# Choosing which score rounds hand their spare columns to the Pool engine, and where the Vector engine prepares them

A Trainium2 kernel in raw Bass, reviewed for correctness before it was run.

## The reference

~~~python
import numpy as np
import jax
import jax.numpy as jnp
def _softmax(x, axis=-1):
    return jax.nn.softmax(x, axis=axis)
def _gelu(x):
    return jax.nn.gelu(x, approximate=True)
def _silu(x):
    return jax.nn.silu(x)
def _sigmoid(x):
    return jax.nn.sigmoid(x)
def _layernorm(x, axis=-1, eps=1e-05):
    m = jnp.mean(x, axis=axis, keepdims=True)
    v = jnp.var(x, axis=axis, keepdims=True)
    return (x - m) / jnp.sqrt(v + eps)
def _scatter_add(tgt, idx, src, axis=0):
    return tgt.at[idx].add(src)
def _segment_sum(src, seg, n):
    return jax.ops.segment_sum(src, seg, n)
kernel_name = 'mk_adaln_d1_jaxref_r4_1a3681'
def setup_inputs(seed: int=0):
    np.random.seed(seed)
    _w = jnp.asarray
    def _L0_attn_setup():
        import jax, jax.numpy as jnp
        import numpy as np
        DIM = 256
        NUM_HEADS = 16
        DIM_HEAD = DIM // NUM_HEADS
        NORM = DIM_HEAD ** (-0.5)
        key = jax.random.key(seed)
        k0, k1, k2, k3 = jax.random.split(key, 4)
        B, N = (2, 512)
        x = jax.random.normal(k0, (B, N, DIM), dtype=jnp.float32)
        Wq = jax.random.normal(k1, (NUM_HEADS, DIM_HEAD, DIM_HEAD), dtype=jnp.float32) * DIM_HEAD ** (-0.5)
        Wp = jax.random.normal(k2, (DIM, DIM), dtype=jnp.float32) * DIM ** (-0.5)
        bp = jax.random.normal(k3, (DIM,), dtype=jnp.float32) * 0.01
        return {'x': x, 'Wq': Wq, 'Wp': Wp, 'bp': bp}
    _L0_attn_in = _L0_attn_setup()
    def _L0_ffn_setup():
        import jax, jax.numpy as jnp
        import numpy as np
        B, S, H, F, G = (8, 512, 256, 1024, 128)
        EPS = 1e-05
        def _dequant(q, scales, g):
            K, N = q.shape
            w = (q.astype(jnp.float32) - 128.0).reshape(K // g, g, N) * scales[:, None, :]
            return w.reshape(K, N)
        key = jax.random.key(seed)
        ks = jax.random.split(key, 8)
        x = jax.random.normal(ks[0], (B, S, H), dtype=jnp.float32)
        ln_gamma = jnp.ones((H,), jnp.float32)
        ln_beta = jnp.zeros((H,), jnp.float32)
        fc1_q = jax.random.randint(ks[1], (H, F), 0, 64, dtype=jnp.int32)
        fc2_q = jax.random.randint(ks[2], (F, H), 0, 64, dtype=jnp.int32)
        fc1_scales = jax.random.uniform(ks[3], (H // G, F), jnp.float32) * 0.02 + 0.001
        fc2_scales = jax.random.uniform(ks[4], (F // G, H), jnp.float32) * 0.02 + 0.001
        fc1_bias = jax.random.normal(ks[5], (F,), jnp.float32) * 0.02
        fc2_bias = jax.random.normal(ks[6], (H,), jnp.float32) * 0.02
        return {'x': x, 'ln_gamma': ln_gamma, 'ln_beta': ln_beta, 'fc1_q': fc1_q, 'fc1_scales': fc1_scales, 'fc1_bias': fc1_bias, 'fc2_q': fc2_q, 'fc2_scales': fc2_scales, 'fc2_bias': fc2_bias}
    _L0_ffn_in = _L0_ffn_setup()
    _L0_c = _w((lambda *s: np.random.randn(*s).astype(np.float32) * 0.05)(1, 256))
    _L0_wmod = _w((lambda *s: np.random.randn(*s).astype(np.float32) * 0.05)(256, 6 * 256) * 256 ** (-0.5))
    _d = {'L0_attn_x': _L0_attn_in['x'], 'L0_attn_Wq': _L0_attn_in['Wq'], 'L0_attn_Wp': _L0_attn_in['Wp'], 'L0_attn_bp': _L0_attn_in['bp'], 'L0_ffn_ln_gamma': _L0_ffn_in['ln_gamma'], 'L0_ffn_ln_beta': _L0_ffn_in['ln_beta'], 'L0_ffn_fc1_q': _L0_ffn_in['fc1_q'], 'L0_ffn_fc1_scales': _L0_ffn_in['fc1_scales'], 'L0_ffn_fc1_bias': _L0_ffn_in['fc1_bias'], 'L0_ffn_fc2_q': _L0_ffn_in['fc2_q'], 'L0_ffn_fc2_scales': _L0_ffn_in['fc2_scales'], 'L0_ffn_fc2_bias': _L0_ffn_in['fc2_bias'], 'L0_c': _L0_c, 'L0_wmod': _L0_wmod}
    _x0 = _d['L0_attn_x']
    _d['L0_attn_x'] = jax.random.normal(jax.random.fold_in(jax.random.key(seed), 1), (1, 4096, 256), dtype=_x0.dtype)
    del _x0
    return _d
def reference(L0_attn_x, L0_attn_Wq, L0_attn_Wp, L0_attn_bp, L0_ffn_ln_gamma, L0_ffn_ln_beta, L0_ffn_fc1_q, L0_ffn_fc1_scales, L0_ffn_fc1_bias, L0_ffn_fc2_q, L0_ffn_fc2_scales, L0_ffn_fc2_bias, L0_c, L0_wmod):
    def _L0_attn_ref(x, Wq, Wp, bp):
        import jax, jax.numpy as jnp
        import numpy as np
        DIM = 256
        NUM_HEADS = 16
        DIM_HEAD = DIM // NUM_HEADS
        NORM = DIM_HEAD ** (-0.5)
        B, N, D = x.shape
        xh = x.reshape(B, N, NUM_HEADS, DIM_HEAD)
        q = jnp.einsum('bnhd,hed->bnhe', xh, Wq)
        scores = jnp.einsum('bnhe,bmhe->bhnm', q, q)
        scores = scores / NORM
        attn = jax.nn.softmax(scores, axis=-1)
        res = jnp.einsum('bhnm,bmhe->bnhe', attn, q)
        y = res.reshape(B, N, D)
        y = y @ Wp.T + bp
        return y
    def _L0_ffn_ref(x, ln_gamma, ln_beta, fc1_q, fc1_scales, fc1_bias, fc2_q, fc2_scales, fc2_bias):
        import jax, jax.numpy as jnp
        import numpy as np
        B, S, H, F, G = (8, 512, 256, 1024, 128)
        EPS = 1e-05
        def _dequant(q, scales, g):
            K, N = q.shape
            w = (q.astype(jnp.float32) - 128.0).reshape(K // g, g, N) * scales[:, None, :]
            return w.reshape(K, N)
        residual = x
        mu = jnp.mean(x, axis=-1, keepdims=True)
        var = jnp.mean(jnp.square(x - mu), axis=-1, keepdims=True)
        h = (x - mu) * jax.lax.rsqrt(var + EPS) * ln_gamma + ln_beta
        hf = h.reshape(-1, H)
        w1 = _dequant(fc1_q, fc1_scales, G)
        y = hf @ w1 + fc1_bias
        y = jax.nn.silu(y)
        w2 = _dequant(fc2_q, fc2_scales, G)
        z = y @ w2 + fc2_bias
        return residual + 0.5 * z.reshape(residual.shape)
    x = L0_attn_x
    mod = (_silu(L0_c) @ L0_wmod).reshape(L0_c.shape[0], 6, 1, -1)
    sa, ca, ga, sb, cb, gb = (mod[:, 0], mod[:, 1], mod[:, 2], mod[:, 3], mod[:, 4], mod[:, 5])
    ga = (2 * (ga >= 0) - 1) * jnp.maximum(jnp.abs(ga), 0.25)
    gb = (2 * (gb >= 0) - 1) * jnp.maximum(jnp.abs(gb), 0.25)
    h = _layernorm(x, axis=-1) * (1 + ca) + sa
    x = x + ga * _L0_attn_ref(h, L0_attn_Wq, L0_attn_Wp, L0_attn_bp)
    h = _layernorm(x, axis=-1) * (1 + cb) + sb
    x = x + gb * _L0_ffn_ref(h, L0_ffn_ln_gamma, L0_ffn_ln_beta, L0_ffn_fc1_q, L0_ffn_fc1_scales, L0_ffn_fc1_bias, L0_ffn_fc2_q, L0_ffn_fc2_scales, L0_ffn_fc2_bias)
    return x
_drawn_inputs = setup_inputs
def setup_inputs(seed=0):
    import zlib
    import numpy as np
    out = dict(_drawn_inputs(seed))
    spreads = {'L0_ffn_ln_gamma': (1.0, 0.2), 'L0_ffn_ln_beta': (0.0, 0.1)}
    factors = {'L0_attn_bp': 50.467, 'L0_ffn_fc1_bias': 64.0, 'L0_ffn_fc2_bias': 64.0}
    for name, (base, spread) in spreads.items():
        noise = np.random.default_rng([zlib.crc32(name.encode()), seed]).standard_normal(out[name].shape)
        drawn = base * np.exp(spread * noise) if base else spread * noise
        out[name] = jnp.asarray(drawn.astype(out[name].dtype))
    for name, factor in factors.items():
        out[name] = (out[name] * factor).astype(out[name].dtype)
    return out
~~~

## The kernel before

This version passed the check below.

Parts that the change does not touch are left out, as marked.

~~~python
from contextlib import ExitStack
import concourse.bass as bass
from concourse import mybir
F32, F16, BF16, I32 = mybir.dt.float32, mybir.dt.float16, mybir.dt.bfloat16, mybir.dt.int32
ALU = mybir.AluOpType
ACT = mybir.ActivationFunctionType
AX = mybir.AxisListType
P = 128
BANK = 512
N, D = 4096, 256
H, E = 16, 16
F = 1024
EPS = 1e-5
TILES = N // P
HALF = N // 2
DC = D // P
FT = F // P
GT = BANK // P
G = N // BANK
E1 = E + 1
KEEP = E - 2
KAPPA_BITS = 13
KAPPA = float(1 << KAPPA_BITS)
REACH = 120.0
Q_HEADS = 4
Q_GROUPS = H // Q_HEADS
GROUPS = G * Q_GROUPS
STEPS = TILES // 2
PAIRS = STEPS * Q_HEADS
S_RING, P_RING, K_RING = 3, 18, 4
BEHIND = 2
K_STEPS = STEPS // 4
K_PAIRS = K_STEPS * Q_HEADS
FILL_K, FILL_Q, FILL_SHIFT = 16 * 8, 16 * 8, 16 * 2
ROUNDS = -(-GROUPS * PAIRS // S_RING)
FIRST = [-(-gg * PAIRS // S_RING) for gg in range(GROUPS + 1)]
TURN_ATT, PROJECT, TURN_Z2, UP, DOWN, PIECES = 0, 2, 6, 8, 24, 40
PARTS = [(0, 2), (2, 4)]
LAST_STORES = [(0, 2), (2, 3), (3, 4)]
def places(gg):
    length = FIRST[gg + 1] - FIRST[gg]
    ahead = S_RING * FIRST[gg] - gg * PAIRS
    rounds = [1] + list(range(4 if ahead == 2 else 3, length, 2))
    return rounds if length == 22 else rounds[:-1]
def units(gg):
    spans, done = [], 0
    for r in range(FIRST[gg + 1] - FIRST[gg]):
        more = 0 if r < 2 else 1 if r in places(gg) else 2
        spans.append((done, done + more))
        done += more
    return spans
def plan():
    pieces, tanhs, hiddens = {}, {}, {}
    for c in range(1, G):
        free = [FIRST[c * Q_GROUPS + g] + r for g in range(Q_GROUPS) for r in places(c * Q_GROUPS + g)]
        normed = FIRST[c * Q_GROUPS] + 20
        free = free[:TURN_Z2] + [at for at in free[TURN_Z2:] if at > normed]
        more, s = PIECES - len(free), 0
        for at in range(FIRST[c * Q_GROUPS], FIRST[(c + 1) * Q_GROUPS]):
            extra = at in tanhs and at not in free and more > 0
            if at in free or extra:
                pieces[at] = (c - 1, s)
                if UP <= s < DOWN and (s - UP) % DC == DC - 1:
                    tanhs[at + 1] = hiddens[at + 2] = (c - 1, (s - UP) // DC)
                s, more = s + 1, more - extra
        assert s == PIECES
    return pieces, tanhs, hiddens
PIECE_IN, TANH_IN, HIDDEN_IN = plan()
SPARE = 128
DIRECT = 2 * BANK - SPARE
LOG2E = 1.4426950408889634
LOWEST = -118.0
ROUNDER = 1.5 * 2.0 ** 23
CENTRE, OFFSET, TRIM = 0.399430805450, 12.935136697, 0.9999978775
SLOPE, RISE = 4.245251170, 6.124500483
LEAD_BITS = float((127 - 7) * 2 ** 23 + 1887232)
def weighed_in(n):
    gg, p = divmod(n, PAIRS)
    for r, (begin, end) in enumerate(units(gg)):
        if begin <= 2 * (p // Q_HEADS) < end:
            return FIRST[gg] + r
    return FIRST[gg + 1]
def in_norms(at):
    gg = max(g for g in range(GROUPS) if FIRST[g] <= at)
    return gg >= Q_GROUPS and gg % Q_GROUPS == 0 and 12 <= at - FIRST[gg] <= 20
SPARE_PAIRS = [(at, at + 1) for at in range(BEHIND, ROUNDS - 2, 2)
               if weighed_in(S_RING * at + 2) >= at + 2 and not in_norms(at + 1 - BEHIND)]
SPARE_ROUNDS = [at for pair in SPARE_PAIRS for at in pair]
MOMENTS_IN = {FIRST[Q_GROUPS * c] + r: (2 * (c - 1) + i, i) for c in range(1, G) for i, r in enumerate((13, 19))}
def pairs_to(n):
    return sum(S_RING * at + 2 <= n for at, _ in SPARE_PAIRS)
def spares_to(at):
    return sum(spare <= at for spare in SPARE_ROUNDS)
def exps_with(n):
    at, i = divmod(n, S_RING)
    return 2 * at + 1 + i // 2
class Scope:
    def __init__(self, ctx, nc, stage):
        self.nc, self.stage, self.stack = nc, stage, ctx.enter_context(ExitStack())
    def take(self, name, words):
        return self.stack.enter_context(self.nc.sbuf_tensor(f"{self.stage}_{name}", [P, words], F32))[:, :]
    def banks(self, name, n):
        return self.stack.enter_context(self.nc.psum_tensor(f"{self.stage}_{name}", [P, n, BANK], F32))[:, :, :]
    def close(self):
        self.stack.close()
def wait(eng, semaphore, value):
    if value > 0:
        eng.wait_ge(semaphore, value)
def keep_running(pe, bank, operand, times):
    for _ in range(times):
        pe.matmul(bank, operand, operand, start=True, stop=True)
def adaln_layer(nc, x, wq_t, wp_t, bp, gamma, beta, fc1_q, fc1_s, fc1_b, fc2_q, fc2_s, fc2_b,
                c_in, wmod, eye, out):
    ctx = ExitStack()
    def sb(name, shape, dt=F32):
        return ctx.enter_context(nc.sbuf_tensor(name, shape, dt))
    def sem(name):
        return ctx.enter_context(nc.semaphore(name))
    with ctx:
        parts_dram = nc.dram_tensor("parts_dram", [2, D, N], F16, kind="Internal").ap()
        shift_dram = nc.dram_tensor("shift_dram", [2, H, N], F16, kind="Internal").ap()
        ident = sb("ident", [P, P])
        values = sb("values", [P, TILES, H, E1])
        keys = sb("keys", [P, K_RING, Q_HEADS, K_STEPS * P], F16)
        asks = sb("asks", [P, H, BANK], F16)
        w1 = sb("w1", [P, DC, F])
        w2 = sb("w2", [P, FT, D])
        wp = sb("wp", [P, DC, D])
        mod = sb("mod", [P, 4, D])
        mod_col = sb("mod_col", [P, 4])
        bp_ga = sb("bp_ga", [P, D])
# ... lines 132 to 143 left out
        double_gain, exp_scale, exp2_scale = gains[:, 0:1], gains[:, 1:2], gains[:, 2:3]
        base = sb("base", [P, GT, D])[:, :, :]
        shift_parts = base.rearrange("p t d -> p (t d)").bitcast(F16).rearrange("p (s b n) -> p s b n", s=2, b=2)
        a = Scope(ctx, nc, "start")
        wmod_sb = a.take("wmod_sb", DC * 6 * D).rearrange("p (k m) -> p k m", k=DC)
# ... lines 149 to 223 left out
        def first_shifts(eng, half):
            for part in range(2):
                row = 64 * half + 62 + part
                eng.dma_start(asks[row:row + 1, :, :], shift_parts[0:H, part, 0, :]).then_inc(shift0_in, 16)
        def load_asks(eng, c, group):
            heads = slice(group * Q_HEADS, (group + 1) * Q_HEADS)
            of_head = parts_dram[:, heads.start * E:heads.stop * E, c * BANK:(c + 1) * BANK].rearrange("s (h e) n -> s e h n", e=E)
            for b in range(2):
                rows = asks[64 * b:64 * b + 64, heads, :]
                eng.dma_start(rows[0:E], of_head[0]).then_inc(q_in[group], 16)
                eng.dma_start(rows[E:2 * E], of_head[1]).then_inc(q_in[group], 16)
                eng.dma_start(rows[2 * E:3 * E], of_head[0]).then_inc(q_in[group], 16)
                eng.dma_start(rows[3 * E:3 * E + KEEP], of_head[1, 0:KEEP]).then_inc(q_in[group], 16)
        def load_shifts(eng, c, group):
            heads = slice(group * Q_HEADS, (group + 1) * Q_HEADS)
            for b in range(2):
                eng.dma_start(asks[64 * b + 62:64 * b + 64, heads, :],
                              shift_dram[:, heads, c * BANK:(c + 1) * BANK]).then_inc(q_in[group], 16)
        FILL_MAX = 16 * 6
        def load_fall(eng, head, slot):
            rows = bass.ds(head * E, E)
            def put(stack, first, parts, src):
                dst = stack[first * E:(first + parts) * E, bass.ds(slot, 1), :].rearrange("s a n -> s (a n)")
                eng.dma_start(dst, src).then_inc(max_stacks, 16)
# ... lines 248 to 255 left out
        with nc.Block() as block:
# ... lines 257 to 301 left out
            def _(pool):
# ... lines 303 to 306 left out
                for g in range(G):
# ... lines 308 to 316 left out
                    pool.wait_ge(mean_done, g)
                    wait(pool, z_turned, g - 1)
                    for t in range(GT):
                        tile = g * GT + t
# ... lines 321 to 325 left out
            def _(act):
# ... lines 327 to 331 left out
                def to_features(g):
                    act.wait_ge(z_turned, g + 1)
                    wait(act, q_tok_mm, g - 1)
                    for k in range(DC):
                        last = act.activation(h_feat[:, g % 2, k, :], ps_turn[:, k, :], ACT.Identity,
# ... lines 337 to 342 left out
                for g in range(G):
                    act.wait_ge(q_feat_mm, g + 1)
                    wait(act, parts_stored[g % 2], (g // 2) * (16 * DC))
                    act.activation(q_parts[:, g % 2, 0, :], ps_qf.rearrange("p k n -> p (k n)"), ACT.Copy, scale=double_gain)\
                       .then_inc(part_hi, 1)
                    if g + 1 < G:
                        to_features(g + 1)
                    act.wait_ge(part_hi, g + 1)
                    wait(act, norm_mm, g)
                    act.activation(squares.rearrange("p k n -> p (k n)"), q_parts[:, g % 2, 0, :], ACT.Square).then_inc(sq_ready, 1)
                    act.wait_ge(q_tok_mm, g + 1)
# ... lines 354 to 365 left out
            def _(pe):
# ... lines 367 to 376 left out
                def turn(g):
                    pe.wait_ge(z_ready, g) if g else pe.wait_ge(z0_ready, 1)
                    wait(pe, h_ready, g)
                    for k in range(DC):
                        for t in range(GT):
                            last = pe.transpose(ps_turn[:, k, t * P:(t + 1) * P], z_tok[:, g % 2, t, k * P:(k + 1) * P], ident[:, :])
                    last.then_inc(z_turned, 1)
                def norms(g):
                    pe.wait_ge(sq_ready, g + 1)
                    q, b = g % 4, g // 4
# ... lines 387 to 397 left out
                for g in range(G):
                    pe.wait_ge(h_ready, g + 1)
                    wait(pe, part_lo, g)
                    for k in range(DC):
                        last = pe.matmul(ps_qf[:, k, :], wq_diag[:, k, :], h_feat[:, g % 2, k, :], start=True, stop=True)
# ... lines 403 to 405 left out
                    if g:
                        norms(g - 1)
                    pe.wait_ge(gains_ready, 1) if g == 0 else pe.wait_ge(v_copied, g)
                    for t in range(GT):
                        for k in range(DC):
# ... lines 411 to 452 left out
            def _(dve):
# ... lines 454 to 468 left out
                def split(g):
                    dve.wait_ge(part_hi, g + 1)
                    dve.scalar_tensor_tensor(out=q_parts[:, g % 2, 1, :], in0=ps_qf.rearrange("p k n -> p (k n)"), scalar=double_gain,
                                             in1=q_parts[:, g % 2, 0, :], op0=ALU.mult, op1=ALU.subtract).then_inc(part_lo, 1)
                def half_tops(b):
                    dve.wait_ge(norm_mm, 4 * b + 4)
# ... lines 475 to 571 left out
                for b in range(2):
# ... lines 573 to 577 left out
                    dve.wait_ge(hi_ready, b + 1)
                    dve.tensor_tensor(shift_parts[:, 1, b, :], shift[:, b, :], shift_parts[:, 0, b, :], ALU.subtract).then_inc(shift_split, 1)
        a.close()
        a = Scope(ctx, nc, "attend")
# ... lines 582 to 612 left out
        def wide(v):
            return v.unsqueeze(1).broadcast_to([P, GT, D])
        def place(n, pairs=1):
            first = 2 * (n % P_RING)
            return probs[:, first:first + 2 * pairs, :]
        def flat(n, lo, hi):
            first = 2 * (n % P_RING)
            return probs[:, first:first + 2, :].rearrange("p s n -> p (s n)")[:, lo:hi]
        def spare_of(at):
            rounds = P_RING // S_RING
            by_round = probs.rearrange("p (a i b) n -> p a i (b n)", i=S_RING, b=2)
            return by_round[:, at % rounds:at % rounds + 2, S_RING - 1, DIRECT:2 * BANK]
        def place_free(eng, n):
            if n >= P_RING:
                eng.wait_ge(steps_done, (n - P_RING) // Q_HEADS + 1)
        def load_x(eng, o):
            eng.dma_start(x_now, x_v[:, o * GT:(o + 1) * GT, :]).then_inc(xn_in, 16)
        def store_y(eng, o, lo, hi):
            eng.dma_start(out_v[:, o * GT + lo:o * GT + hi, :], base[:, lo:hi, :]).then_inc(y_stored, 16)
        with nc.Block() as block:
            @block.sync
# ... lines 634 to 679 left out
            def _(pool):
# ... lines 681 to 686 left out
                def exps(k, at):
                    cols = spare_of(at)
                    wait(pool, spare_done, k)
                    pool.wait_ge(spare_in, k + 1)
                    pool.tensor_tensor(square, spare_part, spare_part, ALU.mult)
                    pool.tensor_scalar(second, spare_part, SLOPE, RISE, ALU.mult, ALU.add)
                    pool.tensor_scalar(bits.bitcast(I32), spare_whole, 2.0 ** 23, LEAD_BITS, ALU.mult, ALU.add).then_inc(spare_step, 1)
                    pool.wait_ge(spare_step, 3 * k + 1)
                    pool.tensor_tensor(second, second, square, ALU.add)
                    pool.tensor_scalar(cols, square, OFFSET, TRIM, ALU.add, ALU.mult).then_inc(spare_step, 1)
                    pool.wait_ge(spare_step, 3 * k + 2)
                    pool.tensor_tensor(second, second, cols, ALU.mult).then_inc(spare_step, 1)
                    pool.wait_ge(spare_step, 3 * k + 3)
                    pool.tensor_tensor(cols, second, bits, ALU.mult).then_inc(spare_done, 1)
                pool.memset(minus_half, -0.5).then_inc(tail_halves, 1)
# ... lines 702 to 739 left out
            def _(pe):
                pe.wait_ge(kappa_in, 16 * 8)
                pe.wait_ge(shift0_in, 16 * 4)
                def scores(n):
# ... lines 744 to 750 left out
                    if p == 0:
                        pe.wait_ge(q_in[group], FILL_Q + (FILL_Q + FILL_SHIFT) * c)
                    if n >= S_RING:
                        pe.wait_ge(copied, n // S_RING) if i == 2 else pe.wait_ge(exps_done, exps_with(n - S_RING))
                        if i == 2 and n // S_RING - 1 in SPARE_ROUNDS:
                            pe.wait_ge(spare_t, spares_to(n // S_RING - 1))
                    for b in range(2):
                        rows, col = slice(64 * b, 64 * b + 64), (j % K_STEPS) * P
# ... lines 759 to 761 left out
                def weigh(gg, unit):
                    j, b = divmod(unit, 2)
                    if unit == 0:
                        pe.wait_ge(sums_cleared, 1) if gg == 0 else pe.wait_ge(group_done, gg)
                    if b == 0:
                        last_pair = gg * PAIRS + Q_HEADS * j + Q_HEADS - 1
# ... lines 768 to 805 left out
                def out_piece(o, s):
                    if TURN_ATT <= s < TURN_ATT + DC:
                        k = s - TURN_ATT
                        if k == 0:
                            wait(pe, y_ready, 2 * o)
                            pe.wait_ge(group_done, Q_GROUPS * o + 2)
                        else:
                            pe.wait_ge(af_ready, 2 * o + 1)
                            pe.wait_ge(group_done, Q_GROUPS * o + 4)
                        turn_att(o, k, ps_out)
                    elif PROJECT <= s < PROJECT + GT:
# ... lines 817 to 823 left out
                    elif TURN_Z2 <= s < TURN_Z2 + DC:
                        k = s - TURN_Z2
                        pe.wait_ge(z2_ready, o + 1) if k == 0 else pe.wait_ge(fi_ready, 2 * o + 1)
                        turn_z2(k, ps_out)
                    elif UP <= s < UP + DC * FT:
# ... lines 829 to 863 left out
                o = G - 1
                pe.wait_ge(copied, ROUNDS - 1)
                pe.wait_ge(group_done, Q_GROUPS * o + 2)
                turn_att(o, 0, ps_scores[:, 4, :])
                for unit in range(units(GROUPS - 1)[-1][1], 2 * STEPS):
# ... lines 869 to 871 left out
                for t in range(3):
                    project(t, projected[t], [0])
                for part, (lo, hi) in enumerate(PARTS):
                    pe.wait_ge(sums_copied, GROUPS + part)
                    turn(half_sums[part], lambda t: sums_sb[:, t * P:(t + 1) * P], range(lo, hi)).then_inc(sums_turned, 1)
                for part, (lo, hi) in enumerate(PARTS):
                    pe.wait_ge(group_done, GROUPS + part)
                    turn(half_att[part], lambda t: att[:, t, P:2 * P], range(lo, hi)).then_inc(att_turned, 1)
# ... lines 880 to 886 left out
                def turn_part(part):
                    lo, hi = PARTS[part]
                    pe.wait_ge(z2_ready, o + part + 1)
                    for k in range(DC):
                        wait(pe, tail_in, DC * part - DC + k + 1 if part else 0)
                        for t in range(lo, hi):
                            col = (t - lo) * P
                            last = by_columns(turned_k[k][:, col:col + P], z2[:, t, k * P:(k + 1) * P], ident[:, :], True, True)
                        last.then_inc(tail_turned, 1)
                turn_part(0)
                for part, (lo, hi) in enumerate(PARTS):
                    cols, width = slice(lo * P, hi * P), (hi - lo) * P
                    for f in range(FT):
                        wait(pe, tail_hidden, FT * part + f - 2)
                        for k in range(DC):
                            if f == 0:
# ... lines 903 to 910 left out
                            if t == lo:
                                pe.wait_ge(tail_hidden, FT * part + f + 1)
                            last = by_columns(summed[t], hidden[:, f, t * P:(t + 1) * P], w2[:, f, :],
                                              f == 0, f == FT - 1)
                        last.then_inc(tail_down, 1)
            @block.vector
            def _(dve):
                def copy_sums(gg):
                    dve.wait_ge(steps_done, STEPS * (gg + 1))
                    dve.tensor_copy(sums_sb, ps_sums).then_inc(sums_copied, 1)
                def divide(gg):
                    c, group = divmod(gg, Q_GROUPS)
                    turned = ps_sums.rearrange("p (t h e) -> p t h e", t=GT, h=Q_HEADS)
                    dve.wait_ge(sums_turned, gg + 1)
                    dve.reciprocal(inverse, turned[:, :, :, E]).then_inc(inverse_ready, 1)
                    dve.wait_ge(inverse_ready, gg + 1)
                    if c > 0 and group == 0:
                        dve.wait_ge(att_turned, 2 * c)
                    cols = slice(group * Q_HEADS * E, (group + 1) * Q_HEADS * E)
                    dve.tensor_tensor(att[:, :, cols].rearrange("p t (h e) -> p t h e", h=Q_HEADS), turned[:, :, :, 0:E],
                                      inverse.unsqueeze(3).broadcast_to([P, GT, Q_HEADS, E]), ALU.mult).then_inc(group_done, 1)
                def take_att(o, k, bank):
                    dve.wait_ge(att_turned, 2 * o + k + 1)
                    dve.tensor_copy(att_feat[:, k, :], bank).then_inc(af_ready, 1)
                def residual(o, b, bank):
                    dve.wait_ge(proj_mm, GT * o + 2 * b + 2)
                    if b == 0:
                        dve.wait_ge(xb_ready, o + 1)
                        wait(dve, base_step, 3 * o)
                    dve.tensor_tensor(x1[:, 2 * b:2 * b + 2, :], bank.rearrange("p (t d) -> p t d", d=D),
                                      x_now[:, 2 * b:2 * b + 2, :], ALU.add).then_inc(x1_ready, 1)
                def copy_scores(at):
                    if at + 1 >= ROUNDS:
                        return
                    n = S_RING * at + 2
                    bank = ps_scores[:, 4:6, :].rearrange("p s n -> p (s n)")
                    dve.wait_ge(scores_ready, n + 1)
                    place_free(dve, n)
                    if at in SPARE_ROUNDS:
                        dve.tensor_copy(flat(n, 0, DIRECT), bank[:, 0:DIRECT]).then_inc(copied, 1)
                        dve.tensor_scalar(flat(n, DIRECT, 2 * BANK), bank[:, DIRECT:2 * BANK], exp2_scale, LOWEST,
                                          ALU.mult, ALU.max).then_inc(spare_t, 1)
                        k = spares_to(at) // 2 - 1
                        if (at - 1, at) in SPARE_PAIRS:
                            dve.wait_ge(spare_t, 2 * k + 2)
                            wait(dve, spare_step, 3 * k - 2)
                            dve.tensor_scalar(spare_whole, spare_of(at - 1), ROUNDER, -ROUNDER, ALU.add, ALU.add).then_inc(spare_n, 1)
                            dve.wait_ge(spare_n, k + 1)
                            dve.scalar_tensor_tensor(out=spare_part, in0=spare_of(at - 1), scalar=CENTRE, in1=spare_whole,
                                                     op0=ALU.add, op1=ALU.subtract).then_inc(spare_in, 1)
                    else:
                        dve.tensor_copy(flat(n, 0, 2 * BANK), bank).then_inc(copied, 1)
                def add_bias(o):
                    dve.wait_ge(xn_in, 16 * (o + 1))
                    dve.tensor_tensor(x_now, x_now, wide(bp_ga[:, :]), ALU.add).then_inc(xb_ready, 1)
                def base_of(o, i):
                    if i == 0:
                        wait(dve, y_stored, 32 * o)
                        if o == 0:
                            dve.wait_ge(shift_stored, 16 * 8)
                        dve.tensor_tensor(base, hid, wide(mod[:, 3, :]), ALU.mult).then_inc(base_step, 1)
                    else:
                        dve.wait_ge(base_step, 3 * o + i)
                        dve.tensor_tensor(base, base, [wide(b2_gb[:, :]), x1][i - 1], ALU.add).then_inc(base_step, 1)
                def bn_stats(src, tiles, done=False):
                    for t in tiles:
                        last = dve.bn_stats(st2[:, t, :], src[:, t, :])
                    if done:
                        last.then_inc(n_stats, 1)
                def bn_aggr(r, n):
                    dve.wait_ge(n_stats, n + 1)
                    for t in range(GT):
                        last = dve.bn_aggr(mo2[:, r, t, :], st2[:, t, :])
                    last.then_inc(n_mom, 1)
                def centre(o, half):
                    wait(dve, base_step, 3 * o)
                    dve.wait_ge(n_mom, 2 * o + 1)
                    for t in range(2 * half, 2 * half + 2):
                        last = dve.scalar_tensor_tensor(out=hid[:, t, :], in0=x1[:, t, :], scalar=mo2[:, 0, t, 0:1], in1=mod[:, 2, :],
                                                        op0=ALU.subtract, op1=ALU.mult)
                    last.then_inc(scaled, 1)
                def modulate(o, half):
                    dve.wait_ge(n_rstd, 2 * o + 1)
                    dve.wait_ge(scaled, 2 * o + half + 1)
                    for t in range(2 * half, 2 * half + 2):
                        last = dve.scalar_tensor_tensor(out=hid[:, t, :], in0=hid[:, t, :], scalar=rs2[:, 0, t:t + 1], in1=mod[:, 1, :],
                                                        op0=ALU.mult, op1=ALU.add)
                    last.then_inc(hid_ready, 1)
                def second_norm(o):
                    dve.wait_ge(n_rstd, 2 * o + 2)
                    wait(dve, z2_turned, 2 * o)
                    for t in range(GT):
                        last = dve.tensor_scalar(z2[:, t, :], hid[:, t, :], mo2[:, 1, t, 0:1], rs2[:, 1, t:t + 1], ALU.subtract, ALU.mult)
                    last.then_inc(z2_ready, 1)
                def norms(o, r):
                    if r == 8:
                        dve.wait_ge(x1_ready, 2 * o + 1)
                        wait(dve, n_mom, 2 * o)
                        bn_stats(x1, range(0, 2))
                    elif r == 12:
# ... lines 1011 to 1038 left out
                def finish_y(o, b, bank):
                    dve.wait_ge(down_mm, GT * o + 2 * b + 2)
                    dve.wait_ge(base_step, 3 * o + 3)
                    dve.tensor_tensor(base[:, 2 * b:2 * b + 2, :], bank.rearrange("p (t d) -> p t d", d=D),
                                      base[:, 2 * b:2 * b + 2, :], ALU.add).then_inc(y_ready, 1)
                def after_piece(o, s):
                    if TURN_ATT <= s < TURN_ATT + DC:
# ... lines 1046 to 1049 left out
                    elif TURN_Z2 <= s < TURN_Z2 + DC:
                        take_z2(o, s - TURN_Z2, ps_out)
                    elif UP <= s < UP + DC * FT and (s - UP) % DC == DC - 1:
                        take_up(o, (s - UP) // DC)
                    elif s in (DOWN + FT - 1, DOWN + 2 * FT - 1):
# ... lines 1055 to 1057 left out
                def modulation(part):
# ... lines 1059 to 1065 left out
                        dve.tensor_tensor(negated, negated, gates, ALU.max).then_inc(mod_step, 1)
                    elif part == 2:
                        dve.wait_ge(mod_step, 4)
                        dve.scalar_tensor_tensor(out=gates, in0=negated, scalar=0.25, in1=sign, op0=ALU.max, op1=ALU.mult).then_inc(mod_step, 1)
                        dve.tensor_scalar(mod[:, 2, :], mod[:, 2, :], 1.0, None, ALU.add).then_inc(mod_step, 1)
                    else:
                        dve.wait_ge(mod_step, 6)
                        dve.tensor_scalar(sign[:, 0, :], mod[:, 3, :], 0.5, None, ALU.mult).then_inc(mod_step, 1)
                        dve.wait_ge(mod_step, 7)
                def weights(part):
                    if part == 0:
                        dve.wait_ge(weights_in, 160)
                        dve.tensor_tensor(bp_ga[:, :], bp_ga[:, :], mod[:, 0, :], ALU.mult).then_inc(w_step, 1)
                        dve.tensor_tensor(b2_gb[:, :], b2_gb[:, :], sign[:, 0, :], ALU.mult).then_inc(w_step, 1)
                    elif part == 1:
                        for k in range(DC):
                            dve.tensor_tensor(wp[:, k, :], wp[:, k, :], mod[:, 0, :], ALU.mult).then_inc(w_step, 1)
                    elif part in (2, 3):
                        k = part - 2
                        dve.scalar_tensor_tensor(out=w1[:, k, :], in0=w1_int[:, k, :], scalar=-128.0, in1=w1_scale[:, k, :],
                                                 op0=ALU.add, op1=ALU.mult).then_inc(w_step, 1)
                    elif part in (4, 5):
                        rows = slice((part - 4) * FT // 2, (part - 3) * FT // 2)
                        dve.scalar_tensor_tensor(out=w2[:, rows, :], in0=w2_int[:, rows, :], scalar=-128.0, in1=w2_scale[:, rows, :],
                                                 op0=ALU.add, op1=ALU.mult).then_inc(w_step, 1)
                    else:
                        dve.wait_ge(w_step, [8, 12][part - 6])
                        for k in range((part - 6) * FT // 2, (part - 5) * FT // 2):
                            dve.tensor_tensor(w2[:, k, :], w2[:, k, :], sign[:, 0, :], ALU.mult).then_inc(w_step, 1)
                for at in range(BEHIND):
                    copy_scores(at)
                for gg in range(GROUPS):
                    c, group = divmod(gg, Q_GROUPS)
                    for r in range(FIRST[gg + 1] - FIRST[gg]):
                        at = FIRST[gg] + r
                        copy_scores(at + BEHIND)
                        if r == 0 and gg > 0:
                            copy_sums(gg - 1)
                        if r == 1 and gg > 0:
                            divide(gg - 1)
                        if at in HIDDEN_IN:
                            finish_hidden(*HIDDEN_IN[at])
                        if at in PIECE_IN:
                            after_piece(*PIECE_IN[at])
                        if c > 0 and group == 0:
                            norms(c - 1, r)
                        if c > 0 and group == 2 and r in (14, 16, 18):
                            base_of(c - 1, (r - 14) // 2)
                        if gg == 0 and 4 <= r < 8:
                            modulation(r - 4)
                        if gg == 1 and 4 <= r < 12:
                            weights(r - 4)
                        if (group, r) == (3, 12):
                            add_bias(c)
                o = G - 1
                take_att(o, 0, ps_scores[:, 4, :])
                dve.wait_ge(steps_done, STEPS * GROUPS)
                for lo, hi in PARTS:
                    cols = slice(lo * P, hi * P)
                    dve.tensor_copy(sums_sb[:, cols], ps_sums[:, cols]).then_inc(sums_copied, 1)
                turned = [bank.rearrange("p (t h e) -> p t h e", t=GT, h=Q_HEADS) for bank in half_sums]
                heads = slice((Q_GROUPS - 1) * Q_HEADS * E, D)
                for part, (lo, hi) in enumerate(PARTS):
                    dve.wait_ge(sums_turned, GROUPS + part)
                    dve.reciprocal(inverse[:, lo:hi, :], turned[part][:, lo:hi, :, E]).then_inc(inverse_ready, 1)
                    dve.wait_ge(inverse_ready, GROUPS + part)
                    dve.tensor_tensor(att[:, lo:hi, heads].rearrange("p t (h e) -> p t h e", h=Q_HEADS), turned[part][:, lo:hi, :, 0:E],
                                      inverse[:, lo:hi, :].unsqueeze(3).broadcast_to([P, hi - lo, Q_HEADS, E]), ALU.mult).then_inc(group_done, 1)
                for part, (lo, hi) in enumerate(PARTS):
                    cols = slice(lo * P, hi * P)
                    dve.wait_ge(att_turned, 2 * o + 2 + part)
                    dve.tensor_copy(att_feat[:, 1, cols], half_att[part][:, cols]).then_inc(af_ready, 1)
                def wide_part(v, part):
                    lo, hi = PARTS[part]
                    return v.unsqueeze(1).broadcast_to([P, hi - lo, D])
                def stats_of_part(src, part, r):
                    n = 2 * part + r
                    for t in range(*PARTS[part]):
                        last = dve.bn_stats(st2[:, t, :], src[:, t, :])
                    last.then_inc(n_stats, 1)
                    dve.wait_ge(n_stats, 2 * o + n + 1)
                    for t in range(*PARTS[part]):
                        last = dve.bn_aggr(mo2[:, r, t, :], st2[:, t, :])
                    last.then_inc(n_mom, 1)
                    dve.wait_ge(n_mom, 2 * o + n + 1)
                dve.wait_ge(z2_turned, 2 * o)
                dve.wait_ge(base_step, 3 * o)
                dve.wait_ge(xb_ready, o + 1)
                for part, (lo, hi) in enumerate(PARTS):
                    tiles = slice(lo, hi)
                    dve.wait_ge(proj_mm, GT * o + hi)
# ... lines 1157 to 1161 left out
                    for t in range(lo, hi):
                        last = dve.scalar_tensor_tensor(out=hid[:, t, :], in0=x1[:, t, :], scalar=mo2[:, 0, t, 0:1], in1=mod[:, 2, :],
                                                        op0=ALU.subtract, op1=ALU.mult)
                    last.then_inc(tail_centred, 1)
                    dve.wait_ge(tail_centred, part + 1)
# ... lines 1167 to 1174 left out
                    for t in range(lo, hi):
                        last = dve.tensor_scalar(z2[:, t, :], hid[:, t, :], mo2[:, 1, t, 0:1], rs2[:, 1, t:t + 1], ALU.subtract, ALU.mult)
                    last.then_inc(z2_ready, 1)
                dve.wait_ge(y_stored, 32 * o)
                for part in range(len(PARTS)):
                    tiles = slice(*PARTS[part])
                    dve.tensor_tensor(base[:, tiles, :], hid[:, tiles, :], wide_part(mod[:, 3, :], part), ALU.mult).then_inc(tail_base, 1)
                    dve.wait_ge(tail_base, 3 * part + 1)
                    dve.tensor_tensor(base[:, tiles, :], base[:, tiles, :], wide_part(b2_gb[:, :], part), ALU.add).then_inc(tail_base, 1)
                    dve.wait_ge(tail_base, 3 * part + 2)
                    dve.tensor_tensor(base[:, tiles, :], base[:, tiles, :], x1[:, tiles, :], ALU.add).then_inc(tail_base, 1)
                dve.wait_ge(tail_base, 3 * len(PARTS))
                for lo, hi in LAST_STORES:
                    dve.wait_ge(tail_down, hi)
                    for t in range(lo, hi):
                        last = dve.tensor_tensor(base[:, t, :], summed[t], base[:, t, :], ALU.add)
                    last.then_inc(y_ready, 1)
_INS = ['L0_attn_x', 'L0_attn_Wq', 'L0_attn_Wp', 'L0_attn_bp', 'L0_ffn_ln_gamma', 'L0_ffn_ln_beta', 'L0_ffn_fc1_q',
        'L0_ffn_fc1_scales', 'L0_ffn_fc1_bias', 'L0_ffn_fc2_q', 'L0_ffn_fc2_scales', 'L0_ffn_fc2_bias', 'L0_c', 'L0_wmod']
def kernel(**inputs):
# ... lines 1195 to 1204 left out
    args = [nc.dram_tensor(name, a.shape, mybir.dt.from_np(a.dtype), kind="ExternalInput").ap() for name, a in arrays.items()]
    out = nc.dram_tensor("out", (1, N, D), F32, kind="ExternalOutput").ap()
# ... lines 1207 to 1210 left out
~~~

## The change

The kernel moves the last 128 columns of some score rounds off the Scalar engine's exponential: the Vector engine splits them into whole and fractional powers of two, and Pool evaluates a polynomial, two rounds at a time. The change picks these pairs greedily from any starting round instead of only even ones. It skips Vector iterations that are already loaded with norm, base, setup or sums work, and pairs that would wrap round the six-round probability ring. The splitting also moves out of `copy_scores` into its own `spare_parts` step, after the sums, divide and hidden work of the iteration, so that the latency-critical copies come first.

~~~diff
--- before.py
+++ after.py
@@ -79,14 +79,29 @@
     for r, (begin, end) in enumerate(units(gg)):
         if begin <= 2 * (p // Q_HEADS) < end:
             return FIRST[gg] + r
     return FIRST[gg + 1]
-def in_norms(at):
+def is_busy(at):
     gg = max(g for g in range(GROUPS) if FIRST[g] <= at)
-    return gg >= Q_GROUPS and gg % Q_GROUPS == 0 and 12 <= at - FIRST[gg] <= 20
-SPARE_PAIRS = [(at, at + 1) for at in range(BEHIND, ROUNDS - 2, 2)
-               if weighed_in(S_RING * at + 2) >= at + 2 and not in_norms(at + 1 - BEHIND)]
+    c, group = divmod(gg, Q_GROUPS)
+    r = at - FIRST[gg]
+    norm = c > 0 and group == 0 and 12 <= r <= 20
+    base = c > 0 and group == 2 and r in (14, 16, 18)
+    setup = gg == 0 and 4 <= r < 8 or gg == 1 and 4 <= r < 12
+    return norm, base or setup or r == 0 and gg > 0 or (group, r) == (3, 12)
+def spare_pairs():
+    pairs, at = [], BEHIND
+    while at + 1 < ROUNDS - 1:
+        norms, others = zip(is_busy(at - BEHIND), is_busy(at + 1 - BEHIND))
+        late_enough = weighed_in(S_RING * at + 2) >= at + 2
+        whole = at % (P_RING // S_RING) + 1 < P_RING // S_RING
+        if late_enough and whole and not any(norms) and not others[1]:
+            pairs.append((at, at + 1))
+        at += 2 if pairs and pairs[-1][0] == at else 1
+    return pairs
+SPARE_PAIRS = spare_pairs()
 SPARE_ROUNDS = [at for pair in SPARE_PAIRS for at in pair]
+PAIR_OF = {last: (k, first) for k, (first, last) in enumerate(SPARE_PAIRS)}
 MOMENTS_IN = {FIRST[Q_GROUPS * c] + r: (2 * (c - 1) + i, i) for c in range(1, G) for i, r in enumerate((13, 19))}
 def pairs_to(n):
     return sum(S_RING * at + 2 <= n for at, _ in SPARE_PAIRS)
 def spares_to(at):
@@ -949,18 +964,19 @@
                     if at in SPARE_ROUNDS:
                         dve.tensor_copy(flat(n, 0, DIRECT), bank[:, 0:DIRECT]).then_inc(copied, 1)
                         dve.tensor_scalar(flat(n, DIRECT, 2 * BANK), bank[:, DIRECT:2 * BANK], exp2_scale, LOWEST,
                                           ALU.mult, ALU.max).then_inc(spare_t, 1)
-                        k = spares_to(at) // 2 - 1
-                        if (at - 1, at) in SPARE_PAIRS:
-                            dve.wait_ge(spare_t, 2 * k + 2)
-                            wait(dve, spare_step, 3 * k - 2)
-                            dve.tensor_scalar(spare_whole, spare_of(at - 1), ROUNDER, -ROUNDER, ALU.add, ALU.add).then_inc(spare_n, 1)
-                            dve.wait_ge(spare_n, k + 1)
-                            dve.scalar_tensor_tensor(out=spare_part, in0=spare_of(at - 1), scalar=CENTRE, in1=spare_whole,
-                                                     op0=ALU.add, op1=ALU.subtract).then_inc(spare_in, 1)
                     else:
                         dve.tensor_copy(flat(n, 0, 2 * BANK), bank).then_inc(copied, 1)
+                def spare_parts(at):
+                    if at in PAIR_OF:
+                        k, first = PAIR_OF[at]
+                        dve.wait_ge(spare_t, 2 * k + 2)
+                        wait(dve, spare_step, 3 * k - 2)
+                        dve.tensor_scalar(spare_whole, spare_of(first), ROUNDER, -ROUNDER, ALU.add, ALU.add).then_inc(spare_n, 1)
+                        dve.wait_ge(spare_n, k + 1)
+                        dve.scalar_tensor_tensor(out=spare_part, in0=spare_of(first), scalar=CENTRE, in1=spare_whole,
+                                                 op0=ALU.add, op1=ALU.subtract).then_inc(spare_in, 1)
                 def add_bias(o):
                     dve.wait_ge(xn_in, 16 * (o + 1))
                     dve.tensor_tensor(x_now, x_now, wide(bp_ga[:, :]), ALU.add).then_inc(xb_ready, 1)
                 def base_of(o, i):
@@ -1104,8 +1120,9 @@
                         if r == 1 and gg > 0:
                             divide(gg - 1)
                         if at in HIDDEN_IN:
                             finish_hidden(*HIDDEN_IN[at])
+                        spare_parts(at + BEHIND)
                         if at in PIECE_IN:
                             after_piece(*PIECE_IN[at])
                         if c > 0 and group == 0:
                             norms(c - 1, r)
~~~

## The check

The check is the build for the chip, then a run in the instruction-level simulator with its race detector on. The run must end, and the outputs must be finite and agree with the reference within bounds. The ways it can end:

A. it passes
B. a data race: two accesses to the same memory (SBUF, PSUM or DRAM) that nothing orders, a PSUM bank conflict among them
C. a semaphore race: a wait that different increments can meet, or an increment or clear that is not ordered with a wait and can change what the wait sees
D. deadlock or hang: instructions wait on each other for ever, whether the build finds the cycle, the simulator stops, or the run times out
E. NaN or inf turns up in an output or on the way
F. wrong values: finite, but they differ from the reference by more than the check allows
G. a read of memory that was never written or still holds another tile's data, or an access out of bounds
H. the build refuses the kernel: no space, an operand or instruction that the hardware rules do not allow, or a check of the builder such as low-precision accumulation
I. the chip stops the program with an error

## The review, before the run

**Ring addressing.** This is the first thing odd starts could break. `spare_of(at)` slices `at % rounds:at % rounds + 2` of six rounds, so `at % 6 == 5` would run past the last row. The `whole` test refuses exactly that case. In the setup section the greedy walk gives (2,3), then (4,5), then skips 6 to 8 and takes (9,10). For 9 the rows are 3 and 4, which are ring slots 11 and 14. `flat` gives 29 % 18 = 11 and 32 % 18 = 14, so the two agree.

**Counts for that odd pair (k = 2).**
- `spare_t` has been raised by rounds 2, 3, 4, 5, 9 and 10, which is 6. The wait is `2 * k + 2` = 6.
- `spare_step` is awaited at `3 * k - 2` = 4, the first increment of `exps(1)`. That increment follows Pool's last read of `spare_whole` and `spare_part`, so the single scratch buffers are safe to overwrite.
- `spare_n` and `spare_in` rise once per pair, in the order of `SPARE_PAIRS`. `PAIR_OF` takes k from the same enumeration.
- `spare_parts(at + BEHIND)` runs after the copy of the pair's last round, in the same iteration. The preloop covers only rounds 0 and 1, which are never spare. The largest last round is 681, reached at iteration 679, so no pair is dropped.

**Same-engine reads.** The Trainium skill's VectorE page warns that a following Vector op can read stale data without a semaphore. The moved block keeps its `spare_t` and `spare_n` waits, so both dependent reads remain ordered.

**Weighing order.** `pairs_to` counts a pair as soon as its first member is needed, so parity does not matter. For (9,10), pair index 29 lies in step 7, unit 14, which `units(0)` places in round 11. That is exactly `at + 2`. The Vector iteration that prepares the pair is 8.

**Deadlock through the move.** Preparation now sits behind `copy_sums`, `divide` and `finish_hidden` of iteration `at - 1`.
- `copy_sums` rounds are excluded by `others[1]`.
- `divide` at r = 1 is allowed, for the pair starting at FIRST+2. PE needs that pair at r = 4 or later, while `divide` is already needed by unit 0 at r = 2, so no cycle forms.
- `finish_hidden` depends on a tanh placed one round earlier and a piece two rounds earlier, both before PE can need this pair.
- `place_free` at iteration x reaches back at most to a pair starting at round x−3, which was prepared at x−4.

**Norm window and Pool moments.** `not any(norms)` leaves pairs with last ≤ FIRST+13 or first ≥ FIRST+23. The old rule gave last ≤ FIRST+13 or first ≥ FIRST+22. The moment rounds 13 and 19 therefore stay between the same neighbours. For odd FIRST (171), a pair starting at FIRST+12 would be weighed at r = 14. That still follows Vector iteration 13, so it holds even if Pool does the moment first.

**PSUM.** PE still waits for `copied`, plus `spare_t` at `spares_to(...)`, before overwriting the third score slot. The `spare_t` wait follows the new list. `spare_parts` touches SBUF only. The tail is no worse, because the old list already allowed the pair (680,681).

**Ring reuse.** The probability columns Pool writes are read by PE after `spare_done` and overwritten only after `steps_done`. Scalar's in-place range up to `DIRECT` is disjoint.

**Builder code.** `zip` of two 2-tuples unpacks correctly, and `at - BEHIND` starts at 0. The loop bound gives a largest first round of 680, the same as before. No visible use of `in_norms` remains.

**Numerics.** The polynomial is unchanged; only which rounds use it shifts.

**Least trust.** The Pool loop that calls `exps` is not shown. If it walked even rounds only, odd pairs would never finish and PE would hang on `spare_done`. The moment rounds are of mixed parity (99, 184), which argues against a stride of two.

Chances: A 88%, B 3%, C 1%, D 5%, E 0.5%, F 1.5%, G 0.5%, H 0.5%, I 0%.

Forecast: A.

## The result

The version passed the check. It also gave the right result on a Trainium2 chip.

## Which parts matter

Each of these was run through the same check:

- the change without its part at lines 1108 to 1108 (from `if at in PIECE_IN:`) of the kernel before: deadlocked ("DeadlockException: Deadlock detected! / simulate(): machine quiescent with 47 timeline(s) still parked — deadlock: /   core 0 I-1198: parked on SemWait { wait: SyncWait { sync_type: semaphore, id: 178, ant_name: Some("scores_ready"), wait_mode: sem_ge_imm, wait_value: Some(32), wait_reg: None }, receive_overhead_ns: 0 }")

## Why

**The call that feeds Pool.** On the Vector engine, `copy_scores(at + BEHIND)` comes first in each iteration and raises `spare_t` in a spare round. The new `spare_parts(at + BEHIND)` follows and raises `spare_in` at a pair's last round. On Pool, `exps(k, ...)` waits with `pool.wait_ge(spare_in, k + 1)` before it computes anything.

The run with the call left out deadlocked. In that version nothing printed raises `spare_in`, so Pool's first `exps` can never pass its wait and `spare_done` stays at 0. The wait by which the Tensor engine then stops is not among the printed lines.

The message names one of 47 parked waits: `scores_ready` at 32. A Vector copy waits at `n + 1` = 3·at + 3, a multiple of 3, so this is not one of those. It fits a wait for pair 31, in round 10. The message names no engine.

By the printed plan, pair (2,3) is first weighed in round 4. So how the stall led to a wait for pair 31 is not settled.

**Position of the call.** `dve.wait_ge(spare_t, 2 * k + 2)` needs the increment made by the copy of the pair's last round, on the same engine. For (9,10), k is 2 and the wait is 6. Rounds 2, 3, 4, 5, 9 and 10 supply it, the last one earlier in the same iteration. Had the call stood before `copy_scores`, the Vector engine would have waited for its own later instruction (not run).

**Odd starts.** The old list began only on even rounds, so `at % 6` was never 5. The new walk reaches round 35, which passes the other tests and where `5:7` runs past the six ring rows. `whole` refuses it, and round 36 is the next start. Without that test the slice would run past the last ring row (not run).

**Which k a pair gets.** `PAIR_OF` numbers pairs in the order of `SPARE_PAIRS`, and `spare_n` and `spare_in` each rise once per pair. The old `spares_to(at) // 2 - 1` gave the same number. `spares_to` and `pairs_to` use the same lists and do not depend on parity.

**Single scratch buffers.** `wait(dve, spare_step, 3 * k - 2)` is the first increment of `exps(k - 1)`. It sits on the instruction that reads `spare_whole`, behind the two that read `spare_part`. Only then are both overwritten. A smaller number would let pair k overwrite inputs Pool still reads (not run).

**Late preparation.** The pair (at, at+1) is prepared in Vector iteration at − 1, and `weighed_in(S_RING * at + 2) >= at + 2` keeps its first use at round at + 2 or later. For (9,10), pair index 29 belongs to unit 14, which falls in round 11: exactly the bound. `others[1]` keeps iterations with `copy_sums` out of the preparing slot.

**Same-engine reads.** The `spare_t` and `spare_n` waits moved with the two Vector instructions, so both dependent reads stay ordered.

The passing run, with the race detector on, supports all of this together. It does not isolate `whole`, the busy rules or the placement after `finish_hidden`; no run varies them. Nothing shown says whether the kernel became faster.

## On a chip

The version also gave the right result on a Trainium2 chip, so the usual open question is answered for that run. The Trainium skill's page on VectorE perf modes says that a Vector instruction can read its predecessor's output stale without a semaphore; the code keeps its waits on `spare_t` and `spare_n`, which guard against that. Speed on the chip is not shown.

## The review in hindsight

The forecast was right. The deciding step was to take the first odd pair, (9,10), and put numbers on it. It checked ring slots 11 and 14 against rows 3 and 4, `spare_t` 6 against `2 * k + 2`, `spare_step` 4 against `3 * k - 2`, and weighing in round 11 against `at + 2`. It also found that `whole` refuses precisely the wrapping case.

It also saw that each call follows the copy of the pair's last round and that no pair is dropped at the end, up to round 681 at iteration 679. The deadlock with the call left out shows how much rests on that.

Its least trusted place, the Pool loop that calls `exps`, lay in lines left out above. It gave a printed reason, the moment rounds 99 and 184 of mixed parity, and the pass bears it out. Its statements about `spare_done` on the Tensor engine also rest on lines left out.

## What to carry to other kernels

When a producer step moves out of a helper into its own call, check that the call is reached for every entry its consumer waits for, and that it follows the increments it waits on in its own engine's order. Here, leaving out that one call deadlocked the kernel. When a list of starts gains a new parity or stride, take the first new entry and recompute ring rows, semaphore targets and first use with real numbers. When dependent Vector instructions are moved, move their semaphore waits too, since the skill's page reports stale reads without them.
